# A change to a kernel

A Trainium2 kernel in raw Bass. Each change is traced through the code before it is run; then its result is given, and at the end why.

## The inputs

The reference program's inputs, by name, type and shape:

~~~text
x: float32 [6250, 128]
src: int32 [100000]
dst: int32 [100000]
edge_type_100: int32 [100000]
edge_type_8: int32 [100000]
L0_gnn_relation_embeds: float32 [100, 128]
L0_gnn_mlp_w1: float32 [128, 512]
L0_gnn_mlp_b1: float32 [512]
L0_gnn_mlp_w2: float32 [512, 128]
L0_gnn_mlp_b2: float32 [128]
L0_gnn_c_r: float32 [1, 128]
L0_gnn_W: float32 [128, 128]
L0_gnn_W_r: float32 [128, 128]
L0_gnn_a: float32 [384]
L1_gnn_weight: float32 [8, 128, 128]
L1_gnn_bias: float32 [128]
~~~

## The kernel

This version passes the check below. Parts that the changes do not touch are left out, as marked.

~~~python
from contextlib import ExitStack
import concourse.bass as bass
from concourse import mybir
ALU = mybir.AluOpType
ACT = mybir.ActivationFunctionType
ENG = mybir.EngineType
F32 = mybir.dt.float32
BF16 = mybir.dt.bfloat16
I32 = mybir.dt.int32
ds = bass.ds
P = 128
N, D = 6250, 128
NW = -(-N // P)
LASTN = N - (NW - 1) * P
E = 100000
EP, EC = 125, 800
R = 100
HID = 512
HK = HID // P
R8 = 8
F_DST, F_POS, F_SRC, F_TYPE, F_MSG, NF = 0, 1, 2, 3, 4, 5
C_A3, C_ONE, C_SRC, C_TYPE, ROW = 128, 129, 130, 131, 132
ACC = 130
T_S, TC, TS = 129, 229, 230
FAR = 1.0e6
OUT = 1048576.0
HB, HS = 4, 6
GA = 4
TURNS_A = -(-(-(-E // P) + NW) // (HB * GA))
CHUNKS_D = TURNS_A * HB * GA
QB, GB = 4, 2
CB = QB * GB
TURNS_B = -(-(-(-E // (P * QB)) + NW) // (HS * GB))
BLOCKS_S = TURNS_B * HS * GB + GB
GC, HC = 4, 4
TURNS_C = CHUNKS_D // (GC * HC)
assert TURNS_C * GC * HC == CHUNKS_D
KD = -(-CHUNKS_D // P)
KS = -(-BLOCKS_S // P)
TAIL = P * QB
TWO_PI_A = 6.28125
TWO_PI_B = 0.0019350051879882812
TWO_PI_C = 6.283185307179586 - TWO_PI_A - TWO_PI_B
PI = 3.1415925
TOP = 3.4028234e38
ROUND = 12582912.0
def build(nc, x, src, dst, t100, t8, emb, w1, b1, w2, b2, c_r, W, W_r, a, w8, bias, out):
    with ExitStack() as ctx:
        def sb(name, shape, dt=F32):
            return ctx.enter_context(nc.sbuf_tensor(name, shape, dt))
        def sem(name):
            return ctx.enter_context(nc.semaphore(name))
        def dram(name, shape, dt=F32):
            return nc.dram_tensor(name, shape, dt, kind="Internal").ap()
        bank = [ctx.enter_context(nc.psum_tensor(f"bank{i}", [P, 512], F32)) for i in range(8)]
        rec_d = dram("rec_d", [E + TAIL, NF])
        rows_d = dram("rows_d", [E + TAIL, ROW])
        msg_d = dram("msg_d", [NW * P * R8, D])
        tabw_d = {s: dram(f"tabw_{s}", [P * k]) for s, k in (("d", KD), ("s", KS))}
        tabi_d = {s: dram(f"tabi_{s}", [2, P * k], I32) for s, k in (("d", KD), ("s", KS))}
        iota_c = sb("iota_c", [P, P])
        iota_p = sb("iota_p", [P, 1])
        iota_cb = sb("iota_cb", [P, P], BF16)
        ident = sb("ident", [P, P])
        identb = sb("identb", [P, P], BF16)
        before = sb("before", [P, P])
        ones = sb("ones", [P, P])
        farrec = sb("farrec", [P, QB * NF])
        chunk_no = sb("chunk_no", [P, KD + KS])
        area = sb("area", [P, NW * ACC + HS * CB * ROW + 2 * CB * P])
        def column(n, dt=F32):
            view = area[0:EP, EC * (NF + n):EC * (NF + n + 1)]
            return view if dt == F32 else view.bitcast(dt)
        rec = area[0:EP, 0:EC * NF].rearrange("p (c f) -> p c f", f=NF)
        edge_i = {k: column(n, I32) for n, k in enumerate(("src", "dst", "t100", "t8"))}
        hi_i = column(4, I32)
        hi = {"src": column(5, BF16)[:, 0:EC], "dst": column(5, BF16)[:, EC:2 * EC]}
        mask = column(6, BF16)[:, 0:EC]
        rank = column(7)
        part = [column(8), column(9)]
        pos = {"src": column(10), "dst": column(11)}
        pos_i = column(12, I32)
        unread = [column(n, BF16)[:, f:f + EC] for n in (7, 8, 9, 12) for f in (0, EC)]
        nexthi = sb("nexthi", [EP, 1], I32)
        nexthif = sb("nexthif", [EP, 1])
        cnt = {k: sb(f"cnt_{k}", [EP, NW]) for k in ("src", "dst")}
        tot = {k: sb(f"tot_{k}", [P, NW]) for k in ("src", "dst")}
        upto = {k: sb(f"upto_{k}", [P, NW]) for k in ("src", "dst")}
        base = {k: sb(f"base_{k}", [EP, NW]) for k in ("src", "dst")}
        signs = sb("signs", [EP, NW + 1])
        halves = sb("halves", [EP, NW])
        nblk = sb("nblk", [P, NW])
        nblk_i = sb("nblk_i", [P, NW], I32)
# ... lines 94 to 100 left out
        falls = sb("falls", [EP, 2])
# ... lines 102 to 114 left out
        HR = 7
# ... lines 116 to 122 left out
        acc = area[:, 0:NW * ACC].rearrange("p (w c) -> p w c", c=ACC)
# ... lines 124 to 186 left out
        posd_made = sem("posd_made")
        posd_step = sem("posd_step")
        posd_cleared = sem("posd_cleared")
        signs_made = sem("signs_made")
        halves_made = sem("halves_made")
        hi_made = sem("hi_made")
        part_made = sem("part_made")
        part_added = sem("part_added")
        recs_out = sem("recs_out")
        slot_out = sem("slot_out")
        tails_made = sem("tails_made")
        tails_out = sem("tails_out")
        weightsT = sem("weightsT")
        wT_copied = sem("wT_copied")
        hid_done = sem("hid_done")
        hid_copied = sem("hid_copied")
        theta_done = sem("theta_done")
        angle = sem("angle")
        cosine = sem("cosine")
# ... lines 206 to 216 left out
        low = sem("low")
        a_rec = [sem(f"a_rec{h}") for h in range(HB)]
        a_idx = [sem(f"a_idx{h}") for h in range(HB)]
        a_one = [sem(f"a_one{h}") for h in range(2)]
# ... lines 221 to 255 left out
        def entries(engine, side, which, first, count, top):
            _, values = nc.values_load_multi_w_load_instructions(
                tab_i[side][which:which + 1, ds(first, count)], engines=[engine], min_val=0, max_val=top,
                skip_runtime_bounds_check_because="the table is clamped to 0..top where it is made")
            return values
        def part_of_table(window, k):
            return table[:, ds(window, 1), k, 0:TC].rearrange("p o c -> p (o c)")
        def since(eng, s, value):
            if not isinstance(value, int) or value > 0:
                eng.wait_ge(s, value)
        def turns(eng, count):
            def run(body):
                body(0)
                with eng.Fori(1, count) as i:
                    body(i)
            return run
        class Chain:
            def __init__(self, eng, s):
                self.eng, self.s, self.n, self.k = eng, s, 0, 0
            def link(self, ins):
                ins.then_inc(self.s, 1)
                self.k += 1
                self.eng.wait_ge(self.s, self.n + self.k)
            def put(self, ins):
                ins.then_inc(self.s, 1)
                self.k += 1
                return self.n + self.k
            def after(self, value):
                self.eng.wait_ge(self.s, value)
            def turn(self, i, each, start=1):
                self.n, self.k = self.n + self.k, 0
                if not isinstance(i, int):
                    self.first, self.each, self.start = self.n, each, start
                    self.n = self.first + (i - start) * each
            def end(self, count):
                assert self.k == self.each, (self.k, self.each)
                self.n, self.k = self.first + (count - self.start) * self.each, 0
        def before2(k, i, slots=HB):
            return (k - 2, i + 1) if k >= 2 else (k - 2 + slots, i)
        block = ctx.enter_context(nc.Block())
        @block.sync
        def _(sp):
            for k, v in (("dst", dst), ("src", src), ("t100", t100), ("t8", t8)):
                sp.dma_start(edge_i[k][:, :], v.rearrange("(p c) -> p c", p=EP)).then_inc(edges_in, 16)
            with nc.allow_non_contiguous_dma(reason="one value of each partition's first edge"):
                sp.dma_start(nexthi[0:EP - 1, :], dst.rearrange("(p c) -> p c", p=EP)[1:EP, 0:1]).then_inc(edges_in, 16)
            sp.dma_start(wsb[:, 0, :], W).then_inc(weights_in, 16)
            sp.dma_start(wsb[:, 1, :], W_r).then_inc(weights_in, 16)
# ... lines 304 to 317 left out
            sp.dma_start(rows_d[E:E + TAIL, :].rearrange("(p q) f -> p (q f)", p=P), far[:, :]).then_inc(tails_out, 16)
            sp.dma_start(rec_d[E:E + TAIL, :].rearrange("(p q) f -> p (q f)", p=P), farrec[:, :]).then_inc(tails_out, 16)
            for n, (s, k) in enumerate((("d", KD), ("s", KS))):
                sp.wait_ge(table_made, n + 1)
                sp.dma_start(tabw_d[s].rearrange("(p k) -> p k", p=P), w128[:, 0:k]).then_inc(table_out, 16)
                sp.dma_start(tabi_d[s].rearrange("t (p k) -> p t k", p=P), wo_i[:, :, 0:k]).then_inc(table_out, 16)
                sp.wait_ge(table_out, 32 * (n + 1))
                sp.dma_start(tab_i[s][:, :], tabi_d[s]).then_inc(tables, 16)
                sp.dma_start(tab_w[s][:, :], tabw_d[s].rearrange("(o c) -> o c", o=1).to_broadcast([P, P * k])).then_inc(tables, 16)
            sp.wait_ge(tables, 64)
            sp.wait_ge(tails_out, 32)
            sp.wait_ge(recs_out, 1)
            @turns(sp, TURNS_A)
            def _(i):
                for k in range(HB):
                    since(sp, a_idx[k], i)
                    o = entries(ENG.SP, "d", 0, (i * HB + k) * GA, GA, E)
                    for j in range(GA):
                        sp.dma_start(rec_a[:, k, j, :], rec_d[ds(o[j], P), :]).then_inc(a_rec[k], 16)
            for k in range(HB):
                sp.wait_ge(a_sent[k], 16 * GA * TURNS_A)
            def load_rows(i, k):
                since(sp, b_sum[k], i)
                o = entries(ENG.SP, "s", 0, (i * HS + k) * GB, GB, E)
                for b in range(GB):
                    sp.dma_start(rows_b[:, k, b, :, :], rows_d[ds(o[b], P * QB), :].rearrange(
                        "(p q) f -> p q f", q=QB)).then_inc(b_rows[k], 16)
            @turns(sp, TURNS_B)
            def _(i):
                for k in range(HS):
                    load_rows(i, k)
            load_rows(TURNS_B, 0)
            msg_v = msg_d.rearrange("(w p r) d -> p w (r d)", p=P, r=R8)
            @turns(sp, NW // HR)
            def _(i):
                for t in range(HR):
                    sp.wait_ge(msg_ready, i * HR + t + 1)
                    sp.dma_start(msg_v[:, ds(i * HR + t, 1), :], msg_o[:, t:t + 1, :]).then_inc(msg_out[t], 16)
            @turns(sp, TURNS_C)
            def _(i):
                for g in range(HC):
                    since(sp, c_msg[g], 16 * GC * i)
                    since(sp, c_one[g], i)
                    o = entries(ENG.SP, "d", 0, i * (GC * HC) + g * GC, GC, E)
                    for j in range(GC):
                        sp.dma_start(rec_c[:, g, j, :], rec_d[ds(o[j], P), :]).then_inc(c_rec[g], 16)
            sp.wait_ge(x_done, 1)
            sp.dma_start(out[0:(NW - 1) * P, :].rearrange("(w p) d -> p w d", p=P), xs[:, 0:NW - 1, :]).then_inc(out_done, 16)
# ... lines 366 to 368 left out
        def _(pool):
# ... lines 370 to 380 left out
            steps.link(nc.gpsimd.memset(farrec[:, :], FAR))
            nc.gpsimd.memset(farrec[:, :].rearrange("p (q f) -> p q f", f=NF)[:, :, F_MSG], 0.0).then_inc(tails_made, 1)
            with pool.Fori(0, NW // HR) as i:
                for t in range(HR):
                    pool.wait_ge(part_made, i * HR + t + 1)
                    nc.gpsimd.tensor_tensor(pos["src"][:, :], pos["src"][:, :], part[t % 2][:, :], ALU.add).then_inc(part_added, 1)
                    pool.wait_ge(mid, i * HR + t + 1)
                    nc.gpsimd.tensor_tensor(part_of_table(i * HR + t, 2), rest[:, t, 0:TC], part_of_table(i * HR + t, 1),
                                            ALU.subtract).then_inc(low, 1)
                    pool.wait_ge(part_added, i * HR + t + 1)
            pool.wait_ge(recs_made, 1)
            pool.wait_ge(flag_i, 1)
            unsorted = nc.values_load(unsorted_i[0:1, 0:1], engines=[ENG.Pool], min_val=0, max_val=1,
                                      skip_runtime_bounds_check_because="the flag is clamped to 0..1")
            with pool.If(unsorted):
                pool.wait_ge(posd_made, 1)
                with pool.Fori(0, EC) as c:
                    nc.gpsimd.tensor_copy(idx_slot[:, :], pos_i[:, ds(c, 1)])
                    nc.gpsimd.tensor_copy(rec_slot[:, :], rec[:, ds(c, 1), :].rearrange("p c f -> p (c f)")).then_inc(pstep, 1)
                    pool.wait_ge(pstep, steps.k + 1 + c)
                    pool.sem_inc(held, 1)
                    nc.gpsimd.indirect_dma_start(
                        out=rec_d[0:E, :], out_offset=bass.IndirectOffsetOnAxis(ap=idx_slot[:, 0:1], axis=0),
                        in_=rec_slot[:, :], in_offset=None, bounds_check=E - 1, oob_is_err=False).then_inc(slot_out, 16)
                    pool.wait_ge(slot_out, 16 * (c + 1))
                    pool.sem_inc(held, 1)
            with pool.Else():
                pool.dma_start(rec_d[0:E, :].rearrange("(p c) f -> p (c f)", p=EP),
                               rec[:, :, :].rearrange("p c f -> p (c f)")).then_inc(slot_out, 16)
                pool.wait_ge(slot_out, 16)
            nc.gpsimd.memset(rows_a[:, :, :, C_ONE], 1.0).then_inc(recs_out, 1)
            nc.gpsimd.memset(acc[:, :, :], 0.0)
            @turns(pool, TURNS_A)
            def _(i):
                for k in range(HB):
                    pool.wait_ge(a_idx[k], i + 1)
                    pool.wait_ge(a_rows[k], i + 1)
                    pool.sem_inc(held, 1)
                    for j in range(GA):
                        nc.gpsimd.indirect_dma_start(
                            out=rows_d[0:E, :], out_offset=bass.IndirectOffsetOnAxis(ap=idx_a[:, k, j:j + 1], axis=0),
                            in_=rows_a[:, k, j, :], in_offset=None, bounds_check=E - 1,
                            oob_is_err=False).then_inc(a_sent[k], 16)
            def windows_of(first, groups):
                return entries(ENG.Pool, "s", 1, first * GB, groups * GB, NW - 1)
            def add_sums(i, k, w):
                pool.wait_ge(b_out[k % 2], HS // 2 * i + k // 2 + 1)
                since(pool, b_added[(k - 1) % 2], HS // 2 * i + (k + 1) // 2)
                pool.sem_inc(held, 1)
                for b in range(GB):
                    if b:
                        pool.wait_ge(b_half, (i * HS + k) * (GB - 1) + b)
                        pool.sem_inc(held, 1)
                    here = acc[:, ds(w[b], 1), :].rearrange("p o c -> p (o c)")
                    nc.gpsimd.tensor_tensor(here, here, sums_b[:, k % 2, b * ACC:(b + 1) * ACC], ALU.add).then_inc(
                        b_half if b < GB - 1 else b_added[k % 2], 1)
            @turns(pool, TURNS_B)
            def _(i):
                straight = isinstance(i, int)
                w = [None] * (3 * GB) + list(windows_of(0, HS - 3)) if straight else windows_of(i * HS - 3, HS)
                for k in range(HS):
                    if k >= 3:
                        add_sums(i, k - 3, w[k * GB:(k + 1) * GB])
                    elif not straight:
                        add_sums(i - 1, k + HS - 3, w[k * GB:(k + 1) * GB])
                    p, n = k % 2, HS // 2 * i + k // 2
                    slot, used = before2(k, i, HS)
                    since(pool, b_sum[slot], used)
                    pool.wait_ge(b_wg[p], n + 1)
                    pool.sem_inc(held, 1)
                    nc.gpsimd.tensor_scalar(cap_b[:, p, :], wg_b[:, p, :], TOP, None, ALU.min).then_inc(b_cap[p], 1)
                    pool.wait_ge(b_cap[p], n + 1)
                    nc.gpsimd.tensor_tensor(onew_b[:, p, :, :], one_a[:, k, :, :],
                                            cap_b[:, p, :].unsqueeze(2).to_broadcast([P, CB, P]),
                                            ALU.mult).then_inc(b_onew[k], 1)
            w = windows_of(TURNS_B * HS - 3, 3)
            for k in range(3):
# ... lines 458 to 461 left out
            def _(i):
                for g in range(HC):
                    pool.wait_ge(c_rec[g], 16 * GC * (i + 1))
                    since(pool, c_sum[g], i)
                    pool.sem_inc(held, 1)
                    for j in range(GC):
                        nc.gpsimd.indirect_dma_start(
                            out=msg_c[:, g, j, :], out_offset=None, in_=msg_d[:, :],
                            in_offset=bass.IndirectOffsetOnAxis(ap=rec_c[:, g, j, F_MSG:F_MSG + 1].bitcast(I32), axis=0),
                            bounds_check=NW * P * R8 - 1, oob_is_err=False).then_inc(c_msg[g], 16)
        @block.vector
        def _(dve):
            v = nc.vector
            steps = Chain(dve, vstep)
            link = steps.link
            v.memset(xs[:, NW - 1, :], 0.0).then_inc(consts, 1)
            v.memset(ones[:, :], 1.0)
            v.memset(crow[:, :], 0.0)
            v.memset(rhs1[:, TC:TS], 0.0)
            v.memset(signs[:, NW:NW + 1], -float(EC))
            link(v.memset(falls[:, :], 0.0))
            dve.wait_ge(iotas, 4)
            v.tensor_scalar(halves[:, :], iota_c[0:EP, 0:NW], -1.0, 0.5, ALU.mult, ALU.add).then_inc(halves_made, 1)
            v.tensor_scalar(before[:, :], iota_c[:, :], iota_p[:, 0:1], None, ALU.is_gt)
            v.tensor_scalar(ident[:, :], iota_c[:, :], iota_p[:, 0:1], None, ALU.is_equal)
            v.tensor_scalar(identb[:, :], iota_c[:, :], iota_p[:, 0:1], None, ALU.is_equal)
            v.tensor_copy(iota_cb[:, :], iota_c[:, :]).then_inc(consts, 1)
            dve.wait_ge(edges_in, 16 * 5)
            link(v.tensor_scalar(hi_i[:, :], edge_i["dst"][:, :], 7, None, ALU.arith_shift_right))
            v.tensor_copy(hi["dst"][:, :], hi_i[:, :]).then_inc(hi_made, 1)
            dve.wait_ge(hi_made, 1)
            link(v.tensor_scalar(hi_i[:, :], edge_i["src"][:, :], 7, None, ALU.arith_shift_right))
            link(v.tensor_copy(hi["src"][:, :], hi_i[:, :]))
            link(v.tensor_tensor(mask[:, 0:EC - 1], hi["dst"][:, 0:EC - 1], hi["dst"][:, 1:EC], ALU.is_gt))
            link(v.tensor_reduce(falls[:, 0:1], mask[:, 0:EC - 1], mybir.AxisListType.X, ALU.add))
            link(v.tensor_scalar(nexthi[0:EP - 1, :], nexthi[0:EP - 1, :], 7, None, ALU.arith_shift_right))
            link(v.tensor_copy(nexthif[0:EP - 1, :], nexthi[0:EP - 1, :]))
            link(v.tensor_tensor(falls[0:EP - 1, 1:2], hi["dst"][0:EP - 1, EC - 1:EC], nexthif[0:EP - 1, :], ALU.is_gt))
            link(v.tensor_tensor(fall[:, :], falls[:, 0:1], falls[:, 1:2], ALU.add))
            with dve.Fori(0, NW // HR) as i:
                steps.turn(i, 1, 0)
                for t in range(HR):
                    last = v.tensor_scalar(unread[t], hi["src"][:, :], iota_c[0:EP, ds(i * HR + t, 1)], 0.0,
                                           ALU.is_equal, ALU.add, accum_out=cnt["src"][:, ds(i * HR + t, 1)])
                link(last)
            steps.end(NW // HR)
            dve.wait_ge(x_in, 32)
            with dve.Fori(0, NW // HR) as i:
                steps.turn(i, 1, 0)
                for t in range(HR):
                    last = v.bn_stats(stats[:, ds(i * HR + t, 1), :].rearrange("p o s -> p (o s)"),
                                      xs[:, ds(i * HR + t, 1), :].rearrange("p o d -> p (o d)"))
                link(last)
            steps.end(NW // HR)
            v.tensor_copy(rec[:, :, F_DST], edge_i["dst"][:, :])
            v.tensor_copy(rec[:, :, F_SRC], edge_i["src"][:, :])
            v.tensor_copy(rec[:, :, F_TYPE], edge_i["t100"][:, :])
            v.scalar_tensor_tensor(rec[:, :, F_MSG].bitcast(I32), edge_i["src"][:, :], float(R8), edge_i["t8"][:, :],
                                   ALU.mult, ALU.add)
            dve.wait_ge(signs_made, NW // HR)
            link(v.tensor_tensor(cnt["dst"][:, :], signs[:, 0:NW], signs[:, 1:NW + 1], ALU.subtract))
            v.tensor_scalar(cnt["dst"][:, :], cnt["dst"][:, :], 0.5, None, ALU.mult).then_inc(counted, 1)
            dve.wait_ge(totals, 1)
            for n, k in enumerate(("dst", "src")):
# ... lines 526 to 528 left out
                link(v.tensor_tensor(base[k][:, :], bank[n][0:EP, 64:64 + NW], junkw[0:EP, :], ALU.add))
            v.tensor_scalar(unsorted_i[:, :], bank[0][0:1, 128:129], 1.0, None, ALU.min).then_inc(flag_i, 1)
            for n, (s, k, size, kk, off) in enumerate((("d", "dst", P, KD, 0), ("s", "src", P * QB, KS, KD))):
                if n:
# ... lines 533 to 548 left out
                v.tensor_copy(wo_i[:, 1, 0:kk], wcol[:, 0:kk])
                v.tensor_scalar(wo_i[:, 0, 0:kk], ocol[:, 0:kk], float(E), None, ALU.min).then_inc(table_made, 1)
            dve.wait_ge(theta_done, 1)
            link(v.tensor_scalar(th[:, :], bank[3][:, 0:R], b2_sb[:, 0:1], None, ALU.add))
# ... lines 553 to 557 left out
            link(v.tensor_scalar(th[:, :], th[:, :], 1.5707963267948966, PI, ALU.add, ALU.min))
            v.tensor_scalar(th[:, :], th[:, :], -PI, None, ALU.max).then_inc(angle, 1)
            v.tensor_copy(rhs1[:, 0:D], wsb[:, 0, :])
            v.tensor_copy(rhs1[:, 128:129], wa[:, 1:2])
            v.tensor_copy(crow[:, 128:129], bank[3][0:1, 128:129])
            dve.wait_ge(cosine, 1)
            v.tensor_scalar(rhs1[:, T_S:TC], whole[:, :], wa[:, 2:3], wa[:, 0:1], ALU.mult, ALU.add).then_inc(rhs_ready, 1)
            def norm(n):
                even_m, even_v, odd_m, odd_v = (stats[:, :, c] for c in (1, 2, 4, 5))
                link(v.tensor_tensor(ln_d[:, :], even_m, odd_m, ALU.subtract))
                link(v.tensor_tensor(ln_m[:, :], even_m, odd_m, ALU.add))
                link(v.tensor_tensor(ln_v[:, :], even_v, odd_v, ALU.add))
                link(v.scalar_tensor_tensor(ln_d[:, :], ln_d[:, :], 0.25, ln_d[:, :], ALU.mult, ALU.mult))
                link(v.scalar_tensor_tensor(ln_v[:, :], ln_v[:, :], 1.0 / D, ln_d[:, :], ALU.mult, ALU.add))
                v.tensor_scalar(ln_v[:, :], ln_v[:, :], 1e-5, None, ALU.add).then_inc(var_ready, 1)
                dve.wait_ge(std_ready, n)
                link(v.reciprocal(ln_r[:, :], ln_d[:, :]))
                v.scalar_tensor_tensor(ln_b[:, :], ln_m[:, :], -0.5, ln_r[:, :], ALU.mult, ALU.mult).then_inc(ln_ready, 1)
            norm(1)
            @turns(dve, NW // HR)
            def _(i):
                def mark(t):
                    return steps.put(v.tensor_scalar(mask[:, :], hi["src"][:, :], iota_c[0:EP, ds(i * HR + t, 1)], None,
                                                     ALU.is_equal))
                def scan(t, marked):
                    steps.after(marked)
                    return steps.put(v.tensor_tensor_scan(rank[:, :], mask[:, :], mask[:, :],
                                                          base["src"][:, ds(i * HR + t, 1)], ALU.add, ALU.max))
                def pick(t, scanned):
                    since(dve, part_added, i * HR + max(t - 1, 0))
                    steps.after(scanned)
                    v.tensor_tensor(part[t % 2][:, :], mask[:, :], rank[:, :], ALU.mult).then_inc(part_made, 1)
                def middle(t):
                    dve.wait_ge(high, i * HR + t + 1)
                    since(dve, low, i * HR + t + 1 - HR)
                    v.tensor_tensor(rest[:, t, 0:TC], bank[2 + t % 4][:, 0:TC], part_of_table(i * HR + t, 0),
                                    ALU.subtract).then_inc(rest_mid, 1)
                steps.turn(i, 2 * HR)
                for t in range(HR + 1):
                    if t < HR:
                        since(dve, part_made, i * HR + t)
                        marked = mark(t)
                    if 1 <= t <= HR:
                        middle(t - 1)
                    if t < HR:
                        scanned = scan(t, marked)
                    if t < HR:
                        pick(t, scanned)
            steps.end(NW // HR)
            dve.wait_ge(part_added, NW)
            v.tensor_copy(rec[:, :, F_POS], pos["src"][:, :]).then_inc(recs_made, 1)
            dve.wait_ge(flag_i, 1)
            unsorted = nc.values_load(unsorted_i[0:1, 0:1], engines=[ENG.DVE], min_val=0, max_val=1,
                                      skip_runtime_bounds_check_because="the flag is clamped to 0..1")
            with dve.If(unsorted):
                dve.wait_ge(low, NW)
                v.memset(pos["dst"][:, :], -1.0).then_inc(posd_cleared, 1)
                dve.wait_ge(posd_cleared, 1)
                with dve.Fori(0, NW) as b:
                    for t, make in enumerate((
                            lambda: v.tensor_scalar(mask[:, :], hi["dst"][:, :], iota_c[0:EP, ds(b, 1)], None, ALU.is_equal),
                            lambda: v.tensor_tensor_scan(rank[:, :], mask[:, :], mask[:, :], base["dst"][:, ds(b, 1)],
                                                         ALU.add, ALU.max),
                            lambda: v.tensor_tensor(part[0][:, :], mask[:, :], rank[:, :], ALU.mult),
                            lambda: v.tensor_tensor(pos["dst"][:, :], pos["dst"][:, :], part[0][:, :], ALU.add))):
                        make().then_inc(posd_step, 1)
                        dve.wait_ge(posd_step, 4 * b + t + 1)
                v.tensor_copy(pos_i[:, :], pos["dst"][:, :]).then_inc(posd_made, 1)
            dve.wait_ge(tables, 64)
            @turns(dve, TURNS_A)
            def _(i):
                steps.turn(i, 3 * HB)
                for k in range(HB):
                    p, n = k % 2, 2 * i + k // 2
                    dve.wait_ge(a_rec[k], 16 * GA * (i + 1))
                    link(v.tensor_tensor(rel_a[:, p, :], rec_a[:, k, :, F_DST],
                                         tab_w["d"][:, ds((i * HB + k) * GA, GA)], ALU.subtract))
                    since(dve, a_turned[p], n)
                    for j in range(GA):
                        last = v.tensor_scalar(one_a[:, p, j, :], iota_cb[:, :], rel_a[:, p, j:j + 1], None, ALU.is_equal)
                    last.then_inc(a_one[p], 1)
                    link(v.scalar_tensor_tensor(q_a[:, p, :], rel_a[:, p, :], -127.0, rel_a[:, p, :], ALU.add, ALU.mult))
                    link(v.tensor_scalar(m_a[:, p, :], q_a[:, p, :], 0.0, OUT, ALU.is_gt, ALU.mult))
                    since(dve, a_sent[k], 16 * GA * i)
                    v.tensor_copy(rows_a[:, k, :, C_SRC:ROW], rec_a[:, k, :, F_SRC:F_TYPE + 1])
                    v.tensor_tensor(idx_a[:, k, :], m_a[:, p, :], rec_a[:, k, :, F_POS], ALU.add).then_inc(a_idx[k], 1)
            steps.end(TURNS_A)
            def one_hot(i, k, windows):
                p, n = k % 2, HS // 2 * i + k // 2
                dve.wait_ge(b_rows[k], 16 * GB * (i + 1))
                link(v.tensor_tensor(rel_b[:, p, :, :], rows_b[:, k, :, :, C_SRC],
                                     windows.unsqueeze(2).to_broadcast([P, GB, QB]), ALU.subtract))
                since(dve, b_onew[k], i)
                v.tensor_tensor(one_a[:, k, :, :], iota_cb[:, :].unsqueeze(1).to_broadcast([P, CB, P]),
                                rel_b[:, p, :, :].rearrange("p b q -> p (b q)").unsqueeze(2).to_broadcast([P, CB, P]),
                                ALU.is_equal).then_inc(b_one[p], 1)
            def score(i, k):
                p, n = k % 2, HS // 2 * i + k // 2
                dve.wait_ge(b_got[p], n + 1)
                since(dve, b_wg[p], n)
                for s in range(CB):
                    last = v.scalar_tensor_tensor(junk_b[:, s, :], iota_c[:, 0:R], rows_b[:, k, s // QB, s % QB, C_TYPE:ROW],
                                                  bank[2 + 2 * p + s // 4][:, (s % 4) * R:(s % 4 + 1) * R],
                                                  ALU.is_equal, ALU.mult, accum_out=sel_b[:, p, s:s + 1])
                link(last)
                link(v.tensor_tensor(sc_b[:, p, :], sel_b[:, p, :],
                                     rows_b[:, k, :, :, C_A3].rearrange("p b q -> p (b q)"), ALU.add))
                v.scalar_tensor_tensor(lr_b[:, p, :], sc_b[:, p, :], 0.2, sc_b[:, p, :], ALU.mult, ALU.max).then_inc(b_lr[p], 1)
            one_hot(0, 0, tab_w["s"][:, 0:GB])
            @turns(dve, TURNS_B)
            def _(i):
                steps.turn(i, 1 + HS * 3)
                link(v.tensor_copy(near_b[:, :], tab_w["s"][:, ds((i * HS + 1) * GB, HS * GB)]))
                for k in range(HS):
                    one_hot(i + (k + 1) // HS, (k + 1) % HS, near_b[:, k * GB:(k + 1) * GB])
                    score(i, k)
# ... lines 674 to 678 left out
            def divide(i):
                w = ds(i * HR, HR)
                link(v.tensor_tensor(acc[:, w, 0:D], acc[:, w, 0:D],
                                     rinv[:, w].unsqueeze(2).to_broadcast([P, HR, D]), ALU.mult))
                v.sem_inc(z_ready, 1)
# ... lines 684 to 703 left out
            def _(i):
                for t in range(HR + 1):
                    if t < HR:
                        dve.wait_ge(h_turned, NW + i * HR + t + 1)
                        v.tensor_copy(hT[:, t, :], bank[t % 2][:, 0:P]).then_inc(hT_ready, 1)
                    if t >= 1:
                        dve.wait_ge(msg_done, i * HR + t)
                        since(dve, msg_out[t - 1], 16 * i)
                        for c in range(2):
                            last = v.tensor_tensor(
                                msg_o[:, t - 1, c * 512:(c + 1) * 512].rearrange("p (r d) -> p r d", d=D),
                                bank[2 + 2 * ((t - 1) % 3) + c][:, :].rearrange("p (r d) -> p r d", d=D),
                                bias_sb[:, :].unsqueeze(1).to_broadcast([P, 4, D]), ALU.add)
                        last.then_inc(msg_sum, 1)
            @turns(dve, TURNS_C)
            def _(i):
                steps.turn(i, HC * (1 + GC))
                for g in range(HC):
                    dve.wait_ge(c_rec[g], 16 * GC * (i + 1))
                    link(v.tensor_tensor(rel_c[:, g, :], rec_c[:, g, :, F_DST],
                                         tab_w["d"][:, ds(i * (GC * HC) + g * GC, GC)], ALU.subtract))
                    since(dve, c_sum[g], i)
                    for j in range(GC):
                        last = v.tensor_scalar(one_c[:, g, j, :], iota_c[:, :], rel_c[:, g, j:j + 1], None, ALU.is_equal)
                    last.then_inc(c_one[g], 1)
                for g in range(HC):
                    w = entries(ENG.DVE, "d", 1, i * (GC * HC) + g * GC, GC, NW - 1)
                    dve.wait_ge(c_sum[g], i + 1)
                    for j in range(GC):
                        here = xs[:, ds(w[j], 1), :].rearrange("p o d -> p (o d)")
                        link(v.tensor_tensor(here, here, bank[g][:, j * D:(j + 1) * D], ALU.add))
                    v.sem_inc(c_added[g], 1)
# ... lines 736 to 738 left out
        def _(act):
# ... lines 740 to 742 left out
            def count_signs(i):
                since(act, signs_made, i)
                for t in range(HR):
                    last = s.activation(signs_out[:, t, :], hi["dst"][:, :], ACT.Sign, bias=halves[:, ds(i * HR + t, 1)],
                                        accum_out=signs[:, ds(i * HR + t, 1)])
                last.then_inc(signs_made, 1)
# ... lines 749 to 759 left out
            def norm_turn(n, t, i):
                since(act, h_turned, (n - 1) * NW + i * HR + t + 1 - HR)
                w = i * HR + t
                s.activation(h_t[:, t, :], xs[:, ds(w, 1), :].rearrange("p o d -> p (o d)"), ACT.Relu,
                             bias=ln_b[:, ds(w, 1)], scale=ln_r[:, ds(w, 1)]).then_inc(h_ready, 1)
# ... lines 765 to 769 left out
            def _(i):
                for t in range(HR):
                    norm_turn(1, t, i)
                for t in range(HR + 2):
                    if t < HR:
                        act.wait_ge(h_turned, i * HR + t + 1)
                        s.copy(hT[:, t, :], bank[t % 2][:, 0:P]).then_inc(hT_ready, 1)
                    if 1 <= t <= HR:
                        act.wait_ge(dense, i * HR + t)
                        s.copy(part_of_table(i * HR + t - 1, 0), bank[2 + (t - 1) % 4][:, 0:TC]).then_inc(high, 1)
                    if t >= 2:
                        act.wait_ge(rest_mid, i * HR + t - 1)
                        s.copy(part_of_table(i * HR + t - 2, 1), rest[:, t - 2, 0:TC]).then_inc(mid, 1)
            act.wait_ge(low, NW)
            def copy_turned(turned, got, ready, p, n, chunks):
                act.wait_ge(turned[p], n + 1)
                since(act, got[p], n)
                s.copy(oneT_a[:, p, 0:chunks, :].rearrange("p j e -> p (j e)"),
                       bank[p][:, :].bitcast(BF16)[:, 0:chunks * P]).then_inc(ready[p], 1)
            @turns(act, TURNS_A)
            def _(i):
                for pair in range(0, HB, 2):
                    for k in (pair, pair + 1):
                        copy_turned(a_turned, a_got, a_oneT, k % 2, 2 * i + k // 2, GA)
                    for k in (pair, pair + 1):
                        p, n = k % 2, 2 * i + k // 2
                        act.wait_ge(a_got[p], n + 1)
                        since(act, a_sent[k], 16 * GA * i)
                        for b in range(2):
                            last = s.copy(rows_a[:, k, 2 * b:2 * b + 2, 0:T_S],
                                          bank[2 + 2 * p + b][:, 0:2 * T_S].rearrange("p (j c) -> p j c", j=2))
                        last.then_inc(a_rows[k], 1)
            copy_turned(b_turned, b_got, b_oneT, 0, 0, CB)
            def sums_out(i, k):
                p, n = k % 2, HS // 2 * i + k // 2
                act.wait_ge(b_sum[k], i + 1)
                since(act, b_added[p], n)
                s.copy(sums_b[:, p, :], bank[6 + p][:, 0:GB * ACC]).then_inc(b_out[p], 1)
            @turns(act, TURNS_B)
            def _(i):
                for k in range(HS):
                    if k >= 3:
                        sums_out(i, k - 3)
                    elif not isinstance(i, int):
                        sums_out(i - 1, k + HS - 3)
                    copy_turned(b_turned, b_got, b_oneT, (k + 1) % 2, HS // 2 * i + (k + 1) // 2, CB)
                    p, n = k % 2, HS // 2 * i + k // 2
                    act.wait_ge(b_lr[p], n + 1)
                    since(act, b_cap[p], n)
                    s.activation(wg_b[:, p, :], lr_b[:, p, :], ACT.Exp, scale=-1.0).then_inc(b_wg[p], 1)
# ... lines 820 to 822 left out
            def _(i):
                act.wait_ge(z_ready, i + 1)
                since(act, x_new, i)
                s.activation(ez[:, :, :], acc[:, ds(i * HR, HR), 0:D], ACT.Relu, scale=-1.0).then_inc(z_down, 1)
                act.wait_ge(z_down, i + 1)
                s.activation(ez[:, :, :], ez[:, :, :], ACT.Exp, scale=-1.0).then_inc(z_exp, 1)
                act.wait_ge(x_new, i + 1)
                s.copy(xs[:, ds(i * HR, HR), :], xn[:, :, :]).then_inc(x_kept, 1)
# ... lines 831 to 835 left out
            def messages(i, last=False):
                for t in range(HR):
                    act.wait_ge(msg_sum, i * HR + t + 1)
                    s.activation(msg_o[:, t, :], msg_o[:, t, :], ACT.Relu).then_inc(msg_ready, 1)
                    if not last:
                        norm_turn(2, t, i + 1)
# ... lines 842 to 844 left out
        def _(pe):
            t_ = nc.tensor
            def mm(o, l, r, start=True, stop=True):
                return t_.matmul(o, l, r, start=start, stop=stop)
# ... lines 849 to 865 left out
            for n, k in enumerate(("dst", "src")):
                mm(bank[n][:, 0:NW], ones[0:EP, :], cnt[k][:, :])
                mm(bank[n][0:EP, 64:64 + NW], before[0:EP, 0:EP], cnt[k][:, :])
            mm(bank[0][0:1, 128:129], fall[:, :], ones[0:EP, 0:1]).then_inc(totals, 1)
            pe.wait_ge(rhs_ready, 1)
            pe.wait_ge(flag_i, 1)
            def turn_features(n, i, t):
                done = (n - 1) * NW + i * HR
                pe.wait_ge(h_ready, done + t + 1)
                since(pe, hT_ready, done + max(t - 1, 0))
                t_.transpose(bank[t % 2][:, 0:P], h_t[:, t, :], ident[:, :]).then_inc(h_turned, 1)
            @turns(pe, NW // HR)
            def _(i):
                for t in range(HR + 1):
                    if t < HR:
                        turn_features(1, i, t)
                    if t >= 1:
                        pe.wait_ge(hT_ready, i * HR + t)
                        since(pe, rest_mid, i * HR + max(t - 4, 0))
                        to = bank[2 + (t - 1) % 4][:, 0:TC]
                        mm(to, hT[:, t - 1, :], rhs1[:, 0:TC], True, False)
                        mm(to, ones[0:1, :], crow[:, 0:TC], False, True).then_inc(dense, 1)
            pe.wait_ge(low, NW)
            pe.wait_ge(tables, 64)
            def turn_one_hot(one, ready, turned, slot, p, n, chunks):
                pe.wait_ge(one[p], n + 1)
                since(pe, ready[p], n)
                for j in range(chunks):
                    last = t_.transpose(bank[p][:, :].bitcast(BF16)[:, j * P:(j + 1) * P], one_a[:, slot, j, :], identb[:, :])
                last.then_inc(turned[p], 1)
            @turns(pe, TURNS_A)
            def _(i):
                for pair in range(0, HB, 2):
                    for k in (pair, pair + 1):
                        turn_one_hot(a_one, a_oneT, a_turned, k % 2, k % 2, 2 * i + k // 2, GA)
                    for k in (pair, pair + 1):
                        p, n = k % 2, 2 * i + k // 2
                        w = entries(ENG.PE, "d", 1, (i * HB + k) * GA, GA, NW - 1)
                        pe.wait_ge(a_oneT[p], n + 1)
                        slot, used = before2(k, i)
                        since(pe, a_rows[slot], used)
                        for j in range(GA):
                            to = bank[2 + 2 * p + j // 2][:, (j % 2) * T_S:(j % 2 + 1) * T_S]
                            for c in range(3):
                                last = mm(to, oneT_a[:, p, j, :], table[:, ds(w[j], 1), c, 0:T_S].rearrange(
                                    "p o c -> p (o c)"), c == 0, c == 2)
                        last.then_inc(a_got[p], 1)
            def src_scores(i, k):
                p, n = k % 2, HS // 2 * i + k // 2
                w = entries(ENG.PE, "s", 1, (i * HS + k) * GB, GB, NW - 1)
                pe.wait_ge(b_oneT[p], n + 1)
                since(pe, b_lr[p], n)
                for j in range(CB):
                    to = bank[2 + 2 * p + j // 4][:, (j % 4) * R:(j % 4 + 1) * R]
                    for c in range(3):
                        last = mm(to, oneT_a[:, p, j, :],
                                  table[:, ds(w[j // QB], 1), c, T_S:TC].rearrange("p o c -> p (o c)"), c == 0, c == 2)
                last.then_inc(b_got[p], 1)
            def weighted_sums(i, k):
                p, n = k % 2, HS // 2 * i + k // 2
                pe.wait_ge(b_onew[k], i + 1)
                since(pe, b_out[p], n)
                for b in range(GB):
                    for q in range(QB):
                        last = mm(bank[6 + p][:, b * ACC:(b + 1) * ACC], onew_b[:, p, b * QB + q, :],
                                  rows_b[:, k, b, q, 0:ACC], q == 0, q == QB - 1)
                last.then_inc(b_sum[k], 1)
            turn_one_hot(b_one, b_oneT, b_turned, 0, 0, 0, CB)
            @turns(pe, TURNS_B)
            def _(i):
                for k in range(HS):
                    src_scores(i, k)
                    turn_one_hot(b_one, b_oneT, b_turned, (k + 1) % HS, (k + 1) % 2, HS // 2 * i + (k + 1) // 2, CB)
                    if k >= 2:
                        weighted_sums(i, k - 2)
                    elif not isinstance(i, int):
                        weighted_sums(i - 1, k + HS - 2)
# ... lines 943 to 946 left out
            def _(i):
                for t in range(HR + 1):
                    if t < HR:
                        turn_features(2, i, t)
                    if t >= 1:
                        pe.wait_ge(hT_ready, NW + i * HR + t)
                        since(pe, msg_sum, i * HR + max(t - 3, 0))
                        for c in range(2):
                            last = mm(bank[2 + 2 * ((t - 1) % 3) + c][:, :], hT[:, t - 1, :], w8v[:, c * 512:(c + 1) * 512])
                        last.then_inc(msg_done, 1)
            pe.wait_ge(msg_sum, NW)
            @turns(pe, TURNS_C)
            def _(i):
                for g in range(HC):
                    pe.wait_ge(c_one[g], i + 1)
                    pe.wait_ge(c_msg[g], 16 * GC * (i + 1))
                    since(pe, c_added[g], i)
                    for j in range(GC):
                        last = mm(bank[g][:, j * D:(j + 1) * D], one_c[:, g, j, :], msg_c[:, g, j, :])
                    last.then_inc(c_sum[g], 1)
_INS = ['x', 'src', 'dst', 'edge_type_100', 'edge_type_8', 'L0_gnn_relation_embeds', 'L0_gnn_mlp_w1', 'L0_gnn_mlp_b1',
        'L0_gnn_mlp_w2', 'L0_gnn_mlp_b2', 'L0_gnn_c_r', 'L0_gnn_W', 'L0_gnn_W_r', 'L0_gnn_a', 'L1_gnn_weight',
        'L1_gnn_bias']
def kernel(**inputs):
# ... lines 971 to 976 left out
    for name in _INS:
        a = _np.ascontiguousarray(inputs[name])
        arrays[f"in_{name}"] = a
        args.append(nc.dram_tensor(f"in_{name}", a.shape, _mybir.dt.from_np(a.dtype), kind="ExternalInput").ap())
    out = nc.dram_tensor("out_x", (N, D), F32, kind="ExternalOutput").ap()
# ... lines 982 to 985 left out
~~~

## The check

Each version is built for the chip and then run in the instruction-level simulator with its race detector on. The run must end, and the outputs must be finite and agree with the reference within bounds. A version can fail by a data race, a semaphore race, a deadlock, NaN or inf, wrong values, a read of memory that it has not written, or a refusal by the build. The simulator fills memory that was never written with NaN and refuses most reads of bytes that still belong to an earlier tile.

## Change 1, to the kernel above

~~~diff
--- before.py
+++ after.py
@@ -28,6 +28,8 @@
 GA = 4
 TURNS_A = -(-(-(-E // P) + NW) // (HB * GA))
 CHUNKS_D = TURNS_A * HB * GA
+FIRST = 25
+TURNS_FIRST = FIRST * EC // (P * HB * GA)
 QB, GB = 4, 2
 CB = QB * GB
 TURNS_B = -(-(-(-E // (P * QB)) + NW) // (HS * GB))
@@ -75,7 +77,7 @@
         edge_i = {k: column(n, I32) for n, k in enumerate(("src", "dst", "t100", "t8"))}
         hi_i = column(4, I32)
         hi = {"src": column(5, BF16)[:, 0:EC], "dst": column(5, BF16)[:, EC:2 * EC]}
-        mask = column(6, BF16)[:, 0:EC]
+        mask = [column(6, BF16)[:, 0:EC], column(6, BF16)[:, EC:2 * EC]]
         rank = column(7)
         part = [column(8), column(9)]
         pos = {"src": column(10), "dst": column(11)}
@@ -193,6 +195,7 @@
         part_made = sem("part_made")
         part_added = sem("part_added")
         recs_out = sem("recs_out")
+        first_out = sem("first_out")
         slot_out = sem("slot_out")
         tails_made = sem("tails_made")
         tails_out = sem("tails_out")
@@ -327,13 +330,16 @@
             sp.wait_ge(tables, 64)
             sp.wait_ge(tails_out, 32)
             sp.wait_ge(recs_out, 1)
-            @turns(sp, TURNS_A)
-            def _(i):
+            def load_records(i):
                 for k in range(HB):
                     since(sp, a_idx[k], i)
                     o = entries(ENG.SP, "d", 0, (i * HB + k) * GA, GA, E)
                     for j in range(GA):
                         sp.dma_start(rec_a[:, k, j, :], rec_d[ds(o[j], P), :]).then_inc(a_rec[k], 16)
+            turns(sp, TURNS_FIRST)(load_records)
+            sp.wait_ge(recs_out, 2)
+            with sp.Fori(TURNS_FIRST, TURNS_A) as i:
+                load_records(i)
             for k in range(HB):
                 sp.wait_ge(a_sent[k], 16 * GA * TURNS_A)
             def load_rows(i, k):
@@ -404,12 +410,17 @@
                         in_=rec_slot[:, :], in_offset=None, bounds_check=E - 1, oob_is_err=False).then_inc(slot_out, 16)
                     pool.wait_ge(slot_out, 16 * (c + 1))
                     pool.sem_inc(held, 1)
+                pool.sem_inc(recs_out, 1)
             with pool.Else():
-                pool.dma_start(rec_d[0:E, :].rearrange("(p c) f -> p (c f)", p=EP),
-                               rec[:, :, :].rearrange("p c f -> p (c f)")).then_inc(slot_out, 16)
+                rec_v = rec_d[0:E, :].rearrange("(p c) f -> p (c f)", p=EP)
+                rec_s = rec[:, :, :].rearrange("p c f -> p (c f)")
+                pool.dma_start(rec_v[0:FIRST, :], rec_s[0:FIRST, :]).then_inc(first_out, 16)
+                pool.dma_start(rec_v[FIRST:EP, :], rec_s[FIRST:EP, :]).then_inc(slot_out, 16)
+                pool.wait_ge(first_out, 16)
+                pool.sem_inc(recs_out, 1)
                 pool.wait_ge(slot_out, 16)
             nc.gpsimd.memset(rows_a[:, :, :, C_ONE], 1.0).then_inc(recs_out, 1)
-            nc.gpsimd.memset(acc[:, :, :], 0.0)
+            pool.wait_ge(recs_out, 2)
             @turns(pool, TURNS_A)
             def _(i):
                 for k in range(HB):
@@ -492,8 +503,8 @@
             dve.wait_ge(hi_made, 1)
             link(v.tensor_scalar(hi_i[:, :], edge_i["src"][:, :], 7, None, ALU.arith_shift_right))
             link(v.tensor_copy(hi["src"][:, :], hi_i[:, :]))
-            link(v.tensor_tensor(mask[:, 0:EC - 1], hi["dst"][:, 0:EC - 1], hi["dst"][:, 1:EC], ALU.is_gt))
-            link(v.tensor_reduce(falls[:, 0:1], mask[:, 0:EC - 1], mybir.AxisListType.X, ALU.add))
+            link(v.tensor_tensor(mask[0][:, 0:EC - 1], hi["dst"][:, 0:EC - 1], hi["dst"][:, 1:EC], ALU.is_gt))
+            link(v.tensor_reduce(falls[:, 0:1], mask[0][:, 0:EC - 1], mybir.AxisListType.X, ALU.add))
             link(v.tensor_scalar(nexthi[0:EP - 1, :], nexthi[0:EP - 1, :], 7, None, ALU.arith_shift_right))
             link(v.tensor_copy(nexthif[0:EP - 1, :], nexthi[0:EP - 1, :]))
             link(v.tensor_tensor(falls[0:EP - 1, 1:2], hi["dst"][0:EP - 1, EC - 1:EC], nexthif[0:EP - 1, :], ALU.is_gt))
@@ -577,32 +588,34 @@
             @turns(dve, NW // HR)
             def _(i):
                 def mark(t):
-                    return steps.put(v.tensor_scalar(mask[:, :], hi["src"][:, :], iota_c[0:EP, ds(i * HR + t, 1)], None,
+                    return steps.put(v.tensor_scalar(mask[t % 2], hi["src"][:, :], iota_c[0:EP, ds(i * HR + t, 1)], None,
                                                      ALU.is_equal))
                 def scan(t, marked):
                     steps.after(marked)
-                    return steps.put(v.tensor_tensor_scan(rank[:, :], mask[:, :], mask[:, :],
+                    return steps.put(v.tensor_tensor_scan(rank[:, :], mask[t % 2], mask[t % 2],
                                                           base["src"][:, ds(i * HR + t, 1)], ALU.add, ALU.max))
                 def pick(t, scanned):
                     since(dve, part_added, i * HR + max(t - 1, 0))
                     steps.after(scanned)
-                    v.tensor_tensor(part[t % 2][:, :], mask[:, :], rank[:, :], ALU.mult).then_inc(part_made, 1)
+                    v.tensor_tensor(part[t % 2][:, :], mask[t % 2], rank[:, :], ALU.mult).then_inc(part_made, 1)
                 def middle(t):
                     dve.wait_ge(high, i * HR + t + 1)
                     since(dve, low, i * HR + t + 1 - HR)
                     v.tensor_tensor(rest[:, t, 0:TC], bank[2 + t % 4][:, 0:TC], part_of_table(i * HR + t, 0),
                                     ALU.subtract).then_inc(rest_mid, 1)
                 steps.turn(i, 2 * HR)
-                for t in range(HR + 1):
-                    if t < HR:
-                        since(dve, part_made, i * HR + t)
-                        marked = mark(t)
-                    if 1 <= t <= HR:
+                since(dve, part_made, i * HR)
+                marked = mark(0)
+                for t in range(HR):
+                    if t:
+                        dve.wait_ge(part_made, i * HR + t)
+                    scanned = scan(t, marked)
+                    if t < HR - 1:
+                        marked = mark(t + 1)
+                    if t:
                         middle(t - 1)
-                    if t < HR:
-                        scanned = scan(t, marked)
-                    if t < HR:
-                        pick(t, scanned)
+                    pick(t, scanned)
+                middle(HR - 1)
             steps.end(NW // HR)
             dve.wait_ge(part_added, NW)
             v.tensor_copy(rec[:, :, F_POS], pos["src"][:, :]).then_inc(recs_made, 1)
@@ -615,10 +628,10 @@
                 dve.wait_ge(posd_cleared, 1)
                 with dve.Fori(0, NW) as b:
                     for t, make in enumerate((
-                            lambda: v.tensor_scalar(mask[:, :], hi["dst"][:, :], iota_c[0:EP, ds(b, 1)], None, ALU.is_equal),
-                            lambda: v.tensor_tensor_scan(rank[:, :], mask[:, :], mask[:, :], base["dst"][:, ds(b, 1)],
+                            lambda: v.tensor_scalar(mask[0][:, :], hi["dst"][:, :], iota_c[0:EP, ds(b, 1)], None, ALU.is_equal),
+                            lambda: v.tensor_tensor_scan(rank[:, :], mask[0][:, :], mask[0][:, :], base["dst"][:, ds(b, 1)],
                                                          ALU.add, ALU.max),
-                            lambda: v.tensor_tensor(part[0][:, :], mask[:, :], rank[:, :], ALU.mult),
+                            lambda: v.tensor_tensor(part[0][:, :], mask[0][:, :], rank[:, :], ALU.mult),
                             lambda: v.tensor_tensor(pos["dst"][:, :], pos["dst"][:, :], part[0][:, :], ALU.add))):
                         make().then_inc(posd_step, 1)
                         dve.wait_ge(posd_step, 4 * b + t + 1)
@@ -642,6 +655,8 @@
                     v.tensor_copy(rows_a[:, k, :, C_SRC:ROW], rec_a[:, k, :, F_SRC:F_TYPE + 1])
                     v.tensor_tensor(idx_a[:, k, :], m_a[:, p, :], rec_a[:, k, :, F_POS], ALU.add).then_inc(a_idx[k], 1)
             steps.end(TURNS_A)
+            dve.wait_ge(recs_out, 2)
+            v.memset(acc[:, :, :], 0.0)
             def one_hot(i, k, windows):
                 p, n = k % 2, HS // 2 * i + k // 2
                 dve.wait_ge(b_rows[k], 16 * GB * (i + 1))
~~~

### Trace

1. The hunks, in order.
- Adds `FIRST = 25` and `TURNS_FIRST`.
- `mask` becomes two bf16 halves of `column(6)`.
- Adds semaphore `first_out`.
- SP: the phase A loads of `rec_d` into `rec_a` are split around `wait_ge(recs_out, 2)`.
- Pool: `sem_inc(recs_out, 1)` in both branches; the sorted store is split at partition 25 (`first_out`, `slot_out`); the `acc` memset is removed; `wait_ge(recs_out, 2)` is added.
- DVE: the sortedness test uses `mask[0]`.
- DVE: `mark`, `scan`, `pick`, `middle` are reordered with `mask[t % 2]` (`vstep`, `part_made`, `rank`, `part`).
- DVE: the unsorted branch uses `mask[0]`.
- DVE: `wait_ge(recs_out, 2)`, then `v.memset(acc...)`.

2. Constants. NW = 49, `TURNS_A` = ceil((782 + 49) / 16) = 52. `TURNS_FIRST` = 20000 // 2048 = 9. SP runs turn 0 straight, `Fori(1, 9)`, then `Fori(9, 52)`: 52 turns in all. Turn 51 reads table entries up to 831, and the table holds 128 × 7 = 896. The waits `a_idx[k] >= i` and `a_rec[k] >= 64 * (i + 1)` keep their values.

3. Can the first nine turns read rows that the second DMA is still writing? The first DMA writes `rec_d` rows 0 to 25 × 800 − 1 = 19999. Turns 0 to 8 cover chunks 0 to 143, each reading `rec_d[ds(o[j], P), :]`. The lines that build the offsets (533 to 548) are left out. The printed budget of 782 + NW chunks allows full chunks plus one partial chunk per window. Under that layout each chunk advances at most 128 rows, so chunk c starts at or below 128c. Chunk 143 then ends by row 18431, which is 1568 rows short of the boundary. Turn 9 could reach row 20479 and stands behind `sp.wait_ge(recs_out, 2)`.

4. Can the wrong increment meet `recs_out >= 1`? In the sorted branch, `pool.wait_ge(first_out, 16)` precedes `sem_inc` (value 1). `pool.wait_ge(slot_out, 16)` precedes the memset, whose completion gives value 2. The Trainium skill, "DMA: Bandwidth & Descriptors", says only the full 16 means all data landed, and warns against two DMAs in flight on one semaphore. Here each DMA has its own semaphore and is waited to 16. In the unsorted branch, `sem_inc` follows the last `wait_ge(slot_out, 16 * (c + 1))`, so all 800 scatters have landed at value 1. The sequencer executes `sem_inc` before it dispatches the memset, so the order 1 then 2 is fixed. Both branches reach exactly 2, and the waits on SP, Pool and DVE are met.

5. Operands of the split store. `rec_s[0:25, :]` and `rec_s[25:125, :]` are [25, 4000] and [100, 4000] fp32. Each row is a contiguous 16000 bytes, with matching shapes in `rec_v`. The partitions come from dim 0, and the destinations are disjoint. Both DMAs follow `pool.wait_ge(recs_made, 1)`.

6. Does phase A, now starting early, overwrite `rec` while the second DMA reads it? `rec` is `area[0:125, 0:4000]`, inside `acc` = `area[:, 0:6370]`. The declarations of `rec_a`, `rows_a`, `one_a` and `idx_a` are left out. The only printed writer of that range at this point was Pool's `acc` memset, and the change removes it. No printed phase A line writes into `area[:, 0:4000]`.

7. The `C_ONE` memset no longer precedes all of phase A. It writes column 129 of `rows_a`. ScalarE writes `0:T_S`, columns 0 to 128, and DVE writes `C_SRC:ROW`, columns 130 and 131. The three sets share no byte. The printed reader of column 129 in phase A is Pool's indirect DMA from `rows_a[:, k, j, :]`. Its old ordering ran through `recs_out`, `a_rec` and `a_idx`. That chain now starts from the earlier increment, and the new `pool.wait_ge(recs_out, 2)` takes its place.

8. The moved `acc` memset, earlier accesses. It covers `rec` and columns 4000 to 6369, that is `edge_i["src"]`, `edge_i["dst"]` and most of `edge_i["t100"]`. The store DMAs and Pool's copies out of `rec` finish before value 2, which DVE waits for. DVE's own reads of `edge_i` lie many linked steps back.

9. The moved memset carries no increment. Is it complete before Pool's first `add_sums`? Its next DVE neighbour is the `link(...)` in `one_hot(0, 0, ...)`, which waits on `vstep`. The Trainium skill, "PSUM — Partial Sum Buffer", states that the VectorE queue is strict FIFO. Later `score(0, 0)` increments `b_lr[0]`, three links further on. From there the chain runs ScalarE `b_wg`, Pool `b_onew`, TensorE `b_sum`, ScalarE `b_out`, and `pool.wait_ge(b_out[k % 2], ...)` before the first read of `acc`. `acc` is therefore zeroed on all 128 partitions before it is added to.

10. `mask[1]` is bf16 elements 800 to 1599 of column 6, which holds 800 fp32 values, so it fits. `unread` uses columns 7, 8, 9 and 12, and no other printed declaration places a view in that half. Its first access is the write by `mark(1)`.

11. The reordered loop, with `vstep` counted from the turn's base.
- t = 0: `mark(0)` gives 1; `scan(0)` waits for 1 and gives 2; `mark(1)` gives 3; `pick(0)` waits for 2.
- t = 1: wait `part_made >= 7i + 1`; `scan(1)` waits for 3 and gives 4; `mark(2)` gives 5; `middle(0)`; `pick(1)` waits for 4.
- t = 6: `mark(6)` gave 13; `scan(6)` gives 14; there is no further mark; `middle(5)`, `pick(6)`, `middle(6)`.
Fourteen puts equal `2 * HR`, so the assert in `end` holds. All increments of `vstep` come from DVE alone.

12. Overwrites in that loop. `mark(2)` writes `mask[0]`, last read by `pick(0)`, and `scan(1)` writes `rank`, also read by `pick(0)`. Both follow `part_made >= 7i + 1`. HR is odd, so `pick(6)` and the next `mark(0)` both use `mask[0]`. `since(dve, part_made, i * HR)` separates them, and it also covers `rank` for `scan(0)` and `mask[1]` from `pick(5)`. `mark(t + 1)` runs beside `scan(t)` on the other half. After turn 6, `wait_ge(part_added, NW)` implies all 49 picks are done before the unsorted branch rewrites `mask[0]`. Every two-input instruction here starts at partition 0.

13. Can the new order close a cycle? `pick(t)` needs `part_added >= 7i + t − 1`. Pool issues the add of window t − 2 after `mid` of window t − 3, which needs `middle(t − 3)`, already issued. The next `pick(0)` needs the add of window 6, hence `mid` of window 5, hence `middle(5)`, which is earlier still. `middle(t)` needs `high` and a `low` from the previous turn, and neither depends on a later DVE step. No cycle forms.

14. Weighing. No traced step ends in a fault. The riskiest new access is SP's early read of `rec_d` during the second store. It is closed by `pool.wait_ge(first_out, 16)`, by the bound 18432 ≤ 20000 and by `sp.wait_ge(recs_out, 2)`. The remaining doubt lies in the left-out table code and buffer declarations, and in SP's registers for one more loop. The version is expected to pass.

Verdict before the run: it passes the check (chance of passing: 82 in 100).

### Result

The version passed the check.

## Why change 1 passed

A near version failed with a data race:

~~~text
RaceCondition: Single-core race (core 0)
READ(area) without proper synchronization with prior op WRITE(area) which is Pool instruction #114, but this READ is only synchronized with Pool instructions through #111. The current op is SDMA packets on SWDGE queue 0 (qPoolDynamic) engines 0,1,2,3,4,5,6,7,8,9,10,11,12,13,14,15 (#2 on engine 0).
Prior Instruction I-1359 :  PL Memset out=[dt.float32@area_set+6499:[[14754, 128], [132, 16]]] mode=Const constant=1065353216  update:S[recs_out]++1
[cut]
~~~

From that version to this one:

~~~diff
--- before.py
+++ after.py
@@ -421,4 +421,5 @@
                 pool.wait_ge(slot_out, 16)
             nc.gpsimd.memset(rows_a[:, :, :, C_ONE], 1.0).then_inc(recs_out, 1)
+            pool.wait_ge(recs_out, 2)
             @turns(pool, TURNS_A)
             def _(i):
~~~

The weakest place is the ones column of `rows_a`. `nc.gpsimd.memset(rows_a[:, :, :, C_ONE], 1.0)` writes it, and Pool's `indirect_dma_start(... in_=rows_a[:, k, j, :])` reads whole rows.

Before the change, the memset's completion was the only increment of `recs_out`. The order ran through `sp.wait_ge(recs_out, 1)`, `a_rec`, `a_idx` and Pool's wait on `a_idx[k]`. The change lets `pool.sem_inc(recs_out, 1)` meet that SP wait before the memset is issued, so the chain no longer covers it for the first nine turns. `pool.wait_ge(recs_out, 2)` restores the order.

The near version lacks that line. The message names the write: a Pool Memset into `area` with steps `[132, 16]` (ROW, and HB × GA = 16 rows), constant 1065353216 (1.0), offset 6499 = 6370 + 129, updating `recs_out`. The reader is SDMA traffic on `qPoolDynamic`, the phase A scatter, which is the only printed Pool DMA that reads `rows_a`, synchronized only through Pool #111, short of #114.

The rule comes from the message, and the semaphore chain comes from the code: being issued later on Pool's queue does not order a DMA's read after a Pool write; Pool must first know the write complete, by a wait or a chain of waits that follows from its completion, or by an explicit drain, and here the wait on the write's completion increment does it. The Trainium skill, "DMA: Bandwidth & Descriptors", states that DMA engines wait on no semaphore and that waits happen on the issuing sequencer. Behaviour on a chip: not run.

The trace in hindsight. The forecast was right, for the right cause. Step 7 decided it: it saw the chain to Pool's scatter starting from the earlier increment and closed it with `pool.wait_ge(recs_out, 2)`. Step 14 named SP's early read of `rec_d` as the riskiest access, while the near version broke at step 7's access.

One count is false: step 9 puts the increment of `b_lr[0]` three links after the link in `one_hot(0, 0, ...)`, but there are four (the `near_b` copy, the next `one_hot` and two in `score`). Its conclusion stands. Step 3 rested on the left-out offset code and step 6 on left-out declarations. The message's offset 6499 puts `rows_a` at 6370, just past `acc` and clear of `rec`. The pass settles the table layout and the race-freedom doubts in the simulator for these inputs, and the build settles SP's registers.

To carry over. When a change adds an earlier increment to a semaphore so that a consumer can start sooner, list every write that the old single increment published and the earlier one does not cover, and check that each of its readers, DMAs issued from the writing engine included, still waits for the later value or is otherwise ordered after that write.
